# A change to a kernel

A Trainium2 kernel in Tile for eight cores. Each change is traced through the code before it is run; then its result is given, and at the end why.

## The kernel

This version passes the check below. Lines that stand in the diff are not repeated here, as marked.

~~~python
import concourse.bass as bass
from concourse import mybir
ALU = mybir.AluOpType
AF = mybir.ActivationFunctionType
AX = mybir.AxisListType
BF = mybir.dt.bfloat16
F32 = mybir.dt.float32
NB = 8
FALLBACK_OVER = 128
N_ACT = 11
N_POOL = [0] * 8
def input_shard_spec():
# ... lines 13 to 41 stand in the diff
    k.Wm = mat("L1_gnn_Wm", 2)
    k.bi = row("L1_gnn_bi")
# ... lines 44 to 50 stand in the diff
    k.w3 = mat("L3_gnn_w3_w", 1)
    k.w4 = mat("L3_gnn_w4_w", 1)
# ... lines 53 to 59 stand in the diff
    ps = k.gps([128, n, 128], BF)
    for i, s in enumerate(src_aps):
        nc.tensor.transpose(ps[:, i, :], s, k.ident[:])
    t = k.const.tile([128, n, 128], BF, name=name)
    nc.vector.tensor_copy(t[:], ps[:])
    return t
def prep0(k):
    nc, sb = k.nc, k.const
    k.ident = sb.tile([128, 128], BF, name="ident")
    nc.gpsimd.memset(k.ident[:], 1.0)
# ... lines 70 to 76 stand in the diff
    a = k.adj
    t = transp(k, [a[:, 0, 0:128], a[:, 1, 0:128], a[:, 0, 128:256], a[:, 1, 128:256]], "adjT")
    k.adjT = t[:].rearrange("p (t s) n -> p t (s n)", t=2)
    k.Wp = sb.tile([128, 2, 256], BF, name="Wp")
    nc.vector.tensor_scalar(k.Wp[:], k.adjT, 0.0, None, op0=ALU.max)
    k.Wn = sb.tile([128, 2, 256], BF, name="Wn_")
    nc.vector.tensor_scalar(k.Wn[:], k.adjT, 0.0, -1.0, op0=ALU.min, op1=ALU.mult)
    k.D = sb.tile([128, 128], BF, name="D")
    nc.vector.tensor_copy(k.D[:], k.ident[:])
    nc.vector.tensor_tensor(k.D[:, 1:128], k.ident[:, 1:128], k.ident[:, 0:127], op=ALU.subtract)
    k.tri = sb.tile([128, 128], BF, name="tri")
    nc.gpsimd.memset(k.tri[:], 1.0)
    nc.gpsimd.affine_select(out=k.tri[:], in_=k.tri[:], compare_op=ALU.is_gt, fill=0.0, base=0, pattern=[[1, 128]], channel_multiplier=-1)
    k.iota = sb.tile([128, 256], F32, name="iota")
    nc.gpsimd.iota(k.iota[:], pattern=[[1, 256]], base=0, channel_multiplier=0, allow_small_or_imprecise_dtypes=True)
    k.eidx = sb.tile([128, 2], F32, name="eidx")
    nc.gpsimd.iota(k.eidx[:], pattern=[[128, 2]], base=0, channel_multiplier=1, allow_small_or_imprecise_dtypes=True)
    k.Z = sb.tile([128, 2, 63], BF, name="Z")
    nc.vector.memset(k.Z[:], 0.0)
    k.ab = sb.tile([128, 2, 2], BF, name="ab")
    nc.vector.tensor_copy(k.ab[:, :, 0], k.a[:])
# ... lines 98 to 104 stand in the diff
    mt = sb.tile([128, 2, 256], F32, name="mt")
    nc.vector.tensor_scalar(mt[:], k.adjT, 0.0, 0.0025, op0=ALU.is_equal, op1=ALU.mult)
    nc.vector.scalar_tensor_tensor(k.maskT[:], k.adjT, 0.5, mt[:], op0=ALU.mult, op1=ALU.add)
    k.We1 = sb.tile([128, 256], BF, name="We1")
    nc.vector.tensor_copy(k.We1[:], k.We[:, 0, 0:1].to_broadcast([128, 256]))
    k.We2 = sb.tile([128, 128], BF, name="We2")
    nc.vector.tensor_copy(k.We2[:], k.We[:, 1, 0:1].to_broadcast([128, 128]))
    k.beh = sb.tile([128, 1], F32, name="beh")
    nc.vector.tensor_scalar(k.beh[:], k.be[:], 0.5, None, op0=ALU.mult)
    qk = transp(k, [k.q[:, 0, :], k.k[:, 0, :]], "qkT")
    gp = k.gps([128, 128], F32)
    nc.tensor.matmul(gp[:], qk[:, 0, :], qk[:, 1, :], start=True, stop=True)
    k.G = sb.tile([128, 128], BF, name="G")
    nc.vector.tensor_copy(k.G[:], gp[:])
    k.WT = sb.tile([128, 3, 128], BF, name="WT")
    for i, w in enumerate((k.w3, k.w4, k.w5)):
        ps = k.gps([128, 128], F32)
        nc.tensor.matmul(ps[:], w[:, 0, 0:128], k.ident[:], start=True, stop=False)
        nc.tensor.matmul(ps[:], w[:, 0, 128:256], k.ident[:], start=False, stop=True)
        nc.vector.tensor_copy(k.WT[:, i, :], ps[:])
    ut = transp(k, [k.u3[:, 0, :], k.u5[:, 0, :]], "UT")
    k.U3T = ut[:, 0, :]
    k.U5h = sb.tile([128, 128], BF, name="U5h")
    nc.vector.tensor_scalar(k.U5h[:], ut[:, 1, :], 0.5, None, op0=ALU.mult)
    k.bz = sb.tile([128, 3], F32, name="bz")
    b = k.b3
    nc.vector.tensor_tensor(k.bz[:, 0:1], b[0][:], b[1][:], op=ALU.add)
# ... lines 132 to 163 stand in the diff
    k.h0T = sb.tile([128, 16 * 128], BF, name="h0T")
    st = sb.tile([128, 16, 6], F32, name="st0")
# ... lines 166 to 185 stand in the diff
    for i in range(2):
        nc.vector.tensor_tensor(g1[:, i, :], hT[:, 1024 * i : 1024 * i + 512], hT[:, 1024 * i + 512 : 1024 * i + 1024], op=ALU.max)
    nc.vector.tensor_tensor(g4[:], g1[:, 0, :], g1[:, 1, :], op=ALU.max)
    hm = sb.tile([128, 1], BF, name="hm")
    nc.vector.reduce_max(hm[:], g4[:], axis=AX.X)
    mx = sp.tile([128, 4], F32, name="mx4")
    for w in range(2):
        for c in range(2):
            ps = k.gps([128, 512], F32)
            nc.tensor.matmul(ps[:], k.Wp[:, w, c * 128 : c * 128 + 128], g4[:], start=True, stop=True)
            nc.vector.reduce_max(mx[:, 2 * w + c : 2 * w + c + 1], ps[:], axis=AX.X)
    dn = k.gps([128, 2, 2], F32)
    for c in range(2):
        s = slice(c * 128, c * 128 + 128)
        nc.tensor.matmul(dn[:, c, 0:1], k.Wn[:, 0, s], hm[:], start=True, stop=False)
        nc.tensor.matmul(dn[:, c, 0:1], k.Wn[:, 1, s], hm[:], start=False, stop=True)
        nc.tensor.matmul(dn[:, c, 1:2], k.Wn[:, 1, s], hm[:], start=True, stop=False)
        nc.tensor.matmul(dn[:, c, 1:2], k.Wp[:, 1, s], hm[:], start=False, stop=True)
    V = nc.vector
    f2 = lambda n: sb.tile([128, 2], F32, name=n)
    up, lo, a2, amb, pos, q2, s2 = (f2(n) for n in ("s_up", "s_lo", "s_a2", "s_amb", "s_pos", "s_q2", "s_s2"))
    V.scalar_tensor_tensor(lo[:], dn[:, :, 0], -1.01, k.blin[:], op0=ALU.mult, op1=ALU.add)
    V.tensor_scalar(a2[:], lo[:], 1e-3, None, op0=ALU.is_lt)
    V.tensor_scalar(amb[:], dn[:, :, 1], 0.0, None, op0=ALU.is_gt)
    V.tensor_tensor(a2[:], a2[:], amb[:], op=ALU.mult)
    V.tensor_scalar(s2[:], lo[:], 1e-3, None, op0=ALU.is_ge)
    V.tensor_tensor(up[:], mx[:, 0:2], mx[:, 2:4], op=ALU.add)
    V.scalar_tensor_tensor(up[:], up[:], 1.01, k.blin[:], op0=ALU.mult, op1=ALU.add)
    V.scalar_tensor_tensor(amb[:], up[:], -1e-3, a2[:], op0=ALU.is_gt, op1=ALU.mult)
    ambb = sb.tile([128, 2], BF, name="ambb")
    V.tensor_copy(ambb[:], amb[:])
    pk = k.gps([128, 4], F32)
    nc.tensor.matmul(pk[:, 0:1], k.tri[:], ambb[:, 0:1], start=True, stop=True)
    nc.tensor.matmul(pk[:, 1:2], k.tri[:], ambb[:, 1:2], start=True, stop=False)
    nc.tensor.matmul(pk[:, 1:2], k.ones[:, 0:128], ambb[:, 0:1], start=False, stop=True)
    nc.tensor.matmul(pk[:, 2:3], k.ones[:, 0:128], ambb[:, 0:1], start=True, stop=False)
    nc.tensor.matmul(pk[:, 2:3], k.ones[:, 0:128], ambb[:, 1:2], start=False, stop=True)
    pks = sb.tile([128, 3], F32, name="pks")
    V.tensor_copy(pks[:], pk[:, 0:3])
    k.Ki = sb.tile([1, 1], mybir.dt.int32, name="Ki")
    V.tensor_copy(k.Ki[:], pks[0:1, 2:3])
    V.scalar_tensor_tensor(q2[:], k.eidx[:], pks[:, 2:3], pks[:, 0:2], op0=ALU.add, op1=ALU.subtract)
    V.tensor_tensor(pos[:], pks[:, 0:2], q2[:], op=ALU.subtract)
    V.tensor_tensor(pos[:], pos[:], amb[:], op=ALU.mult)
    V.tensor_tensor(pos[:], pos[:], q2[:], op=ALU.add)
    P = sb.tile([128, 2, 256], BF, name="Pm")
    for c in range(2):
        V.tensor_scalar(P[:, c, :], k.iota[:], pos[:, c : c + 1], None, op0=ALU.is_equal)
    k.WA = sb.tile([128, 2, 256], BF, name="WA")
    wp = k.gps([128, 2, 256], F32)
    for w in range(2):
        for c in range(2):
            nc.tensor.matmul(wp[:, w, :], k.adj[:, c, w * 128 : w * 128 + 128], P[:, c, :], start=(c == 0), stop=(c == 1))
    V.tensor_copy(k.WA[:], wp[:])
    pc = k.gps([128, 2, 2], F32)
    for o in range(2):
        for c in range(2):
            nc.tensor.matmul(pc[:, o, :], P[:, c, o * 128 : o * 128 + 128], k.ab[:, c, :], start=(c == 0), stop=(c == 1))
    pr = k.gps([1, 256], F32)
    for c in range(2):
        nc.tensor.matmul(pr[:], k.blin[:, c : c + 1], P[:, c, :], start=(c == 0), stop=(c == 1))
    V.tensor_copy(k.Z[:, :, 31:32], pc[:, :, 0:1])
    k.nbA = f2("nbA")
    V.tensor_scalar(k.nbA[:], pc[:, :, 1], -1.0, None, op0=ALU.mult)
    k.brow = sb.tile([1, 256], BF, name="brow")
    nc.scalar.activation(k.brow[:], pr[:], AF.Copy)
    V.tensor_scalar(q2[:], pos[:], 127.5, None, op0=ALU.is_ge)
    V.tensor_tensor(q2[:], q2[:], s2[:], op=ALU.mult)
    V.tensor_scalar(a2[:, 0:1], pks[:, 2:3], 128.5, None, op0=ALU.is_lt)
    c2 = sb.tile([128, 2], BF, name="c2")
    V.scalar_tensor_tensor(c2[:], q2[:], a2[:, 0:1], k.a[:], op0=ALU.mult, op1=ALU.mult)
    gp = k.gps([128, 1], F32)
    for c in range(2):
        nc.tensor.matmul(gp[:], k.adj[:, c, 128:256], k.qa[:, c : c + 1], start=(c == 0), stop=False)
    for c in range(2):
        nc.tensor.matmul(gp[:], k.adj[:, c, 128:256], c2[:, c : c + 1], start=False, stop=(c == 1))
# ... lines 262 to 272 stand in the diff
    nc.vector.tensor_copy(v[:], ps[:, 1, :])
    nc.scalar.activation(
        nu[:].rearrange("p (r k) d -> p r k d", k=8),
        ps[:, 0, :].rearrange("p (k r) -> p r k", k=8).unsqueeze(3).to_broadcast([128, 32, 8, 2]),
        AF.Identity, bias=k.nbA[:, o : o + 1], scale=-1.0)
    return v, nu
def maxblock(eng, M, v, nu, r0, R):
    eng.tensor_tensor(
        M[:].rearrange("p i (j d) -> p i j d", d=2),
        v[:].rearrange("p (j d) -> p j d", d=2).unsqueeze(1).to_broadcast([128, R * 8, 128, 2]),
        nu[:, r0 * 8 : r0 * 8 + R * 8, :].unsqueeze(2).to_broadcast([128, R * 8, 128, 2]),
        op=ALU.max)
def contract(k, E, M, o, r0, R, first=False):
    Mv = M[:].rearrange("p (r t g) j -> p r g t j", t=2, g=4)
    for r in range(r0, r0 + R):
        for g in range(4):
            k.nc.tensor.matmul(
                E[32 * g : 32 * g + 32, :, :], k.Z[:, o, 31 - r : 63 - r], Mv[:, r - r0, g, :, :],
# ... lines 291 to 312 stand in the diff
        nc.tensor.matmul(ps[:, t, :], hT[:, t * 128 : t * 128 + 128], k.WA[:, 0, 0:128], start=True, stop=False)
        nc.tensor.matmul(ps[:, t, :], k.ones[0:1, 0:128], k.brow[:, 0:128], start=False, stop=True)
    s.uT = wk.tile([128, 2, 128], BF, tag="uT", name="uT")
    nc.vector.tensor_copy(s.uT[:], ps[:])
    return s
def l0_pairs(k, b, s):
    nc = k.nc
    hT2 = k.h0T[:, 256 * b : 256 * b + 256].unsqueeze(1).to_broadcast([128, 2, 256])
    E = k.eps.tile([128, 2, 256], F32, tag="E", name="E")
# ... lines 322 to 331 stand in the diff
            A = k.afp.tile([128, 4, 256], F32, tag=f"A{t}", name="A")
            for q in range(2):
                nc.tensor.matmul(A[:, 2 * q : 2 * q + 2, :], k.WA[:, 1, 0:128], hT2, start=True, stop=True)
            AFT.append(A)
    D4, I4 = (x[:].rearrange("p (k r) -> p k r", r=32) for x in (k.D, k.ident))
    ra = 32 - na
    rp = ra - npl
    jobs = [(i / max(na, 1), "A", ra + i, 1) for i in range(na)]
    jobs += [(i / max(npl, 1), "P", rp + i, 1) for i in range(npl)]
    nd = (rp + RD - 1) // RD
    jobs += [(i / nd, "D", i * RD, min(RD, rp - i * RD)) for i in range(nd)]
    for _, kind, r, R in sorted(jobs):
        if kind == "A":
            M = k.mpool.tile([128, 8, 256], BF, tag="MA", name="MA")
            for t in range(2):
# ... lines 347 to 354 stand in the diff
            maxblock(nc.vector if kind == "D" else nc.gpsimd, M, s.v, s.nu, r, R)
        contract(k, E, M, 0, r, R)
# ... lines 357 to 362 stand in the diff
    P = wk.tile([128, 2, 256], BF, tag="P", name="P")
    sm = sp.tile([128, 2], F32, tag="sm", name="sm")
    for t in range(2):
        nc.scalar.activation(P[:, t, :], E[:, t, :], AF.Exp, bias=mx[:, t : t + 1], scale=0.8, accum_out=sm[:, t : t + 1])
    nc.vector.reciprocal(sm[:], sm[:])
    nc.vector.tensor_scalar(sm[:], sm[:], 0.5, None, op0=ALU.mult)
    pp = k.gps([128, 2, 256], BF)
    for tj in range(2):
        for ti in range(2):
            nc.tensor.transpose(pp[:, tj, ti * 128 : ti * 128 + 128], P[:, ti, tj * 128 : tj * 128 + 128], k.ident[:])
    PT = wk.tile([128, 2, 256], BF, tag="PT", name="PT")
    nc.vector.tensor_copy(PT[:], pp[:])
    O = k.gps([128, 2, 128], F32)
    for ti in range(2):
        for tj in range(2):
            nc.tensor.matmul(O[:, ti, :], PT[:, tj, ti * 128 : ti * 128 + 128], h[:, tj, :], start=(tj == 0), stop=(tj == 1))
# ... lines 379 to 478 stand in the diff
            for t in range(2):
                nc.tensor.matmul(mps[:, i, :], h[:, 2 * i + t, :], k.adjT[:, t, :], start=(t == 0), stop=(t == 1))
        mT = wk.tile([128, 512], BF, tag="mT", name="mT")
        nc.scalar.activation(mT[:], mps[:].rearrange("p i n -> p (i n)"), AF.Copy)
        tz = []
        for w in (1, 0):
            zp = k.gps([128, 512], F32)
            nc.tensor.matmul(zp[:], k.U3T, hT[:], start=True, stop=False)
            nc.tensor.matmul(zp[:], k.WT[:, w, :], mT[:], start=False, stop=True)
            t_ = wk.tile([128, 512], BF, tag=f"tz{w}", name=f"tz{w}")
            nc.scalar.activation(t_[:], zp[:], AF.Tanh, bias=k.bz[:, w : w + 1], scale=0.5)
            tz.append(t_)
        tr, tzz = tz
        q = wk.tile([128, 512], BF, tag="q", name="q")
        nc.vector.tensor_tensor(q[:], tr[:], hT[:], op=ALU.mult)
        hp = k.gps([128, 512], F32)
        nc.tensor.matmul(hp[:], k.WT[:, 2, :], mT[:], start=True, stop=False)
        nc.tensor.matmul(hp[:], k.U5h[:], hT[:], start=False, stop=False)
        nc.tensor.matmul(hp[:], k.U5h[:], q[:], start=False, stop=True)
        hv = wk.tile([128, 512], BF, tag="hv", name="hv")
        nc.scalar.activation(hv[:], hp[:], AF.Tanh, bias=k.bz[:, 2:3])
        nc.vector.tensor_scalar(tzz[:], tzz[:], 0.5, 0.5, op0=ALU.mult, op1=ALU.add)
        nc.vector.tensor_tensor(hv[:], hv[:], hT[:], op=ALU.subtract)
        nc.vector.tensor_tensor(hv[:], tzz[:], hv[:], op=ALU.mult)
        hT2 = k.st3.tile([128, 512], BF, tag="h3T", name="h3T")
        nc.vector.tensor_tensor(hT2[:], hT[:], hv[:], op=ALU.add)
        hT = hT2
        ps = k.gps([128, 4, 128], BF)
        for t in range(4):
            nc.tensor.transpose(ps[:, t, :], hT[:, t * 128 : t * 128 + 128], k.ident[:])
        if step < 4:
# ... lines 510 to 517 stand in the diff
    ev = k.outp.tile([128, 8, 512], BF, name=f"ev{p}")
    with tc.collective(replica_groups=[list(range(8))], shared_outs=[ev[:]], sems=1) as cc:
        (recv,) = cc.sems
        inc = cc.remote_dma_broadcast_einops(ev[:], y[:], remote_sem=recv, repeat="R p f -> S p R f")
        cc.wait_inc(recv, inc, acquire=[ev[:]])
    ov = out[:, :, :].rearrange("(r q i) (t p) d -> q p r (i t) d", r=8, q=4, i=2, p=128)
    for r in range(8):
        eng = nc.sync if r % 2 == 0 else nc.scalar
        eng.dma_start(out=ov[p][:, r, :, :], in_=ev[:, r, :].rearrange("p (a d) -> p a d", d=128))
def kernel(tc, ins, outs):
    k = K()
# ... lines 529 to 545 stand in the diff
                tc.psum_pool(name="afp", bufs=1, reuse_waits="tile") as k.afp,
                tc.psum_pool(name="gps1", bufs=2, reuse_waits="tile") as gp1,
            ):
                k.gps = lambda shape, dt: gp1.tile(shape, dt, tag="g", name="g")
                s = l0_setup(k, 0)
# ... lines 551 to 564 stand in the diff
~~~

## The check

Each version is built for the chip and then run in the instruction-level simulator with its race detector on. The run must end, and the outputs must be finite and agree with the reference within bounds. A version can fail by a data race, a semaphore race, a deadlock, NaN or inf, wrong values, a read of memory that it has not written, or a refusal by the build. The simulator fills memory that was never written with NaN and refuses most reads of bytes that still belong to an earlier tile. Tile gives a tile its slot at its first write; tiles of one tag take their slots in the order in which the code first writes them, while other ready work may be reordered; a deadlock over slots is found when the kernel is built.

## Change 1, to the kernel above

~~~diff
--- before.py
+++ after.py
@@ -13,29 +13,31 @@
     return {"x": (("core_a", "core_b", "hbm"), None, None)}
 class K:
     pass
-def load_weights(k, ins):
+def load_first(k, ins):
     nc, sb = k.nc, k.const
     k.adj = sb.tile([128, 2, 256], BF, name="adj")
-    nc.sync.dma_start(out=k.adj[:], in_=ins["adj"][:, :].rearrange("(t p) m -> p t m", p=128))
     k.xin = sb.tile([128, 16, 128], BF, name="xin")
     xr = ins["x"][:, :, :].rearrange("b (t p) d -> p (b t) d", p=128)
     for q in range(4):
         eng = nc.sync if q % 2 == 0 else nc.scalar
         eng.dma_start(out=k.xin[:, 4 * q : 4 * q + 4, :], in_=xr[:, 4 * q : 4 * q + 4, :])
-    def col(name, n):
-        t = sb.tile([128, n], BF, name="c_" + name)
-        nc.gpsimd.dma_start(out=t[:], in_=ins[name][:].rearrange("(c p) -> p c", p=128))
-        return t
+    nc.sync.dma_start(out=k.adj[:], in_=ins["adj"][:, :].rearrange("(t p) m -> p t m", p=128))
+    k.blin = col(k, ins, "L0_gnn_b_lin", 2)
+    k.a = col(k, ins, "L0_gnn_a", 2)
+def col(k, ins, name, n):
+    t = k.const.tile([128, n], BF, name="c_" + name)
+    k.nc.sync.dma_start(out=t[:], in_=ins[name][:].rearrange("(c p) -> p c", p=128))
+    return t
+def load_rest(k, ins):
+    nc, sb = k.nc, k.const
     def mat(name, chunks):
         t = sb.tile([128, chunks, ins[name].shape[1]], BF, name="m_" + name)
         nc.sync.dma_start(out=t[:], in_=ins[name][:, :].rearrange("(c p) m -> p c m", p=128))
         return t
     def row(name):
         t = sb.tile([1, 128], BF, name="r_" + name)
-        nc.gpsimd.dma_start(out=t[:], in_=ins[name][:].rearrange("(o m) -> o m", o=1))
+        nc.sync.dma_start(out=t[:], in_=ins[name][:].rearrange("(o m) -> o m", o=1))
         return t
-    k.blin = col("L0_gnn_b_lin", 2)
-    k.a = col("L0_gnn_a", 2)
     k.Wi = mat("L1_gnn_Wi", 1)
     k.We = mat("L1_gnn_We", 2)
     k.Wnn = mat("L1_gnn_Wn", 2)
@@ -44,7 +46,7 @@
     k.bn = row("L1_gnn_bn")
     k.bm = row("L1_gnn_bm")
     k.be = sb.tile([128, 1], BF, name="be")
-    nc.gpsimd.dma_start(out=k.be[:], in_=ins["L1_gnn_be"][:].rearrange("(o m) -> o m", o=1).to_broadcast([128, 1]))
+    nc.sync.dma_start(out=k.be[:], in_=ins["L1_gnn_be"][:].rearrange("(o m) -> o m", o=1).to_broadcast([128, 1]))
     k.q = mat("L2_gnn_q", 1)
     k.k = mat("L2_gnn_k", 1)
     k.v = mat("L2_gnn_v", 1)
@@ -53,7 +55,22 @@
     k.w5 = mat("L3_gnn_w5_w", 1)
     k.u3 = mat("L3_gnn_u3_w", 1)
     k.u5 = mat("L3_gnn_u5_w", 1)
-    k.b3 = [col("L3_gnn_" + n, 1) for n in ("w3_b", "u3_b", "w4_b", "w5_b", "u5_b")]
+    k.b3 = [col(k, ins, "L3_gnn_" + n, 1) for n in ("w3_b", "u3_b", "w4_b", "w5_b", "u5_b")]
+def rsqrt(k, y, v, n, tag):
+    V, sp = k.nc.vector, k.small
+    I32 = mybir.dt.int32
+    w = sp.tile([128, n], F32, tag=tag + "w", name="rw")
+    g = sp.tile([128, n], I32, tag=tag + "g", name="rg")
+    t = sp.tile([128, n], F32, tag=tag + "t", name="rt")
+    V.tensor_scalar(w[:], v, 1e-5, None, op0=ALU.add)
+    V.tensor_scalar(g[:], w[:].bitcast(I32), 1, None, op0=ALU.arith_shift_right)
+    V.tensor_scalar(g[:], g[:], -1.0, float(0x5F3759DF), op0=ALU.mult, op1=ALU.add)
+    z = g[:].bitcast(F32)
+    for it in range(3):
+        V.tensor_tensor(t[:], z, z, op=ALU.mult)
+        V.scalar_tensor_tensor(t[:], t[:], -0.5, w[:], op0=ALU.mult, op1=ALU.mult)
+        V.scalar_tensor_tensor(y, t[:], 1.5, z, op0=ALU.add, op1=ALU.mult)
+        z = y
 def transp(k, src_aps, name):
     nc = k.nc
     n = len(src_aps)
@@ -70,7 +87,7 @@
     nc.gpsimd.affine_select(out=k.ident[:], in_=k.ident[:], compare_op=ALU.is_equal, fill=0.0, base=0, pattern=[[-1, 128]], channel_multiplier=1)
     k.id125 = sb.tile([128, 128], BF, name="id125")
     nc.vector.tensor_scalar(k.id125[:], k.ident[:], 1.25, None, op0=ALU.mult)
-    k.ones = sb.tile([128, 256], BF, name="ones")
+    k.ones = sb.tile([128, 512], BF, name="ones")
     nc.vector.memset(k.ones[:], 1.0)
     k.mhalf = sb.tile([128, 16], F32, name="mhalf")
     nc.vector.memset(k.mhalf[:], -0.5)
@@ -98,7 +115,7 @@
     nc.vector.tensor_copy(k.ab[:, :, 1], k.blin[:])
     k.qa = sb.tile([128, 2], BF, name="qa")
     nc.vector.tensor_scalar(k.qa[:], k.a[:], 0.25, None, op0=ALU.mult)
-    k.X = [sb.tile([128, 2, 128], F32, name=f"X{b}") for b in range(NB)]
+    k.X = [sb.tile([128, 4, 128], F32, name=f"X{p}") for p in range(4)]
 def prep1(k):
     nc, sb = k.nc, k.const
     k.maskT = sb.tile([128, 2, 256], BF, name="maskT")
@@ -132,32 +149,41 @@
     nc.vector.tensor_tensor(k.bz[:, 1:2], b[2][:], b[1][:], op=ALU.add)
     nc.vector.tensor_tensor(k.bz[:, 2:3], b[3][:], b[4][:], op=ALU.add)
     nc.vector.tensor_scalar(k.bz[:, 0:2], k.bz[:, 0:2], 0.5, None, op0=ALU.mult)
-    for b in range(NB):
-        nc.gpsimd.tensor_scalar(k.X[b][:], k.xin[:, 2 * b : 2 * b + 2, :], 0.5, None, op0=ALU.add)
-def layernorm(k, b, h_out):
+    k.LB = sb.tile([128, NB, 512], BF, name="LB")
+    nc.gpsimd.memset(k.LB[:], 0.0)
+    for p in range(4):
+        nc.gpsimd.tensor_scalar(k.X[p][:], k.xin[:, 4 * p : 4 * p + 4, :], 0.5, None, op0=ALU.add)
+def layernorm(k, p, h_out, relu):
     nc, sp = k.nc, k.small
-    X = k.X[b]
-    st = sp.tile([128, 2, 6], F32, tag="st", name="st")
-    mv = sp.tile([128, 2, 2], F32, tag="mv", name="mv")
-    for t in range(2):
-        nc.vector.bn_stats(st[:, t, :], X[:, t, :])
-    for t in range(2):
-        nc.vector.bn_aggr(mv[:, t, :], st[:, t, :])
-    rs = sp.tile([128, 2], F32, tag="rs", name="rs")
+    st = sp.tile([128, 4, 6], F32, tag="st", name="st")
+    mv = sp.tile([128, 4, 2], F32, tag="mv", name="mv")
+    X = k.X[p]
+    for c in range(4):
+        nc.vector.bn_stats(st[:, c, :], X[:, c, :])
+    for c in range(4):
+        nc.vector.bn_aggr(mv[:, c, :], st[:, c, :])
+    rs = sp.tile([128, 4], F32, tag="rs", name="rs")
     nc.gpsimd.tensor_scalar(rs[:], mv[:, :, 1], 1e-5, None, op0=ALU.add)
-    nc.gpsimd.tensor_tensor(rs[:], rs[:], k.mhalf[:, 0:2], op=ALU.pow)
-    nm = sp.tile([128, 2], F32, tag="nm", name="nm")
+    nc.gpsimd.tensor_tensor(rs[:], rs[:], k.mhalf[:, 0:4], op=ALU.pow)
+    if not relu:
+        for c in range(4):
+            eng = nc.vector if c < 3 else nc.gpsimd
+            eng.tensor_scalar(h_out[:, c, :], X[:, c, :], mv[:, c, 0:1], rs[:, c : c + 1], op0=ALU.subtract, op1=ALU.mult)
+        return
+    nm = sp.tile([128, 4], F32, tag="nm", name="nm")
     nc.vector.scalar_tensor_tensor(nm[:], mv[:, :, 0], -1.0, rs[:], op0=ALU.mult, op1=ALU.mult)
-    for t in range(2):
-        nc.scalar.activation(h_out[:, t, :], X[:, t, :], AF.Relu, bias=nm[:, t : t + 1], scale=rs[:, t : t + 1])
-def to_feat(k, h, tag, cp):
+    for c in range(4):
+        nc.scalar.activation(h_out[:, c, :], X[:, c, :], AF.Relu, bias=nm[:, c : c + 1], scale=rs[:, c : c + 1])
+def to_feat(k, h, o, relu):
     nc = k.nc
-    ps = k.gps([128, 2, 128], BF)
-    for t in range(2):
+    ps = k.gps([128, 4, 128], BF)
+    for t in range(4):
         nc.tensor.transpose(ps[:, t, :], h[:, t, :], k.ident[:])
-    o = k.work.tile([128, 256], BF, tag=tag, name=tag)
-    cp(o[:], ps[:].rearrange("p t n -> p (t n)"))
-    return o
+    pf = ps[:].rearrange("p t n -> p (t n)")
+    if relu:
+        nc.vector.tensor_scalar(o, pf, 0.0, None, op0=ALU.max)
+    else:
+        nc.vector.tensor_copy(o, pf)
 def prologue(k):
     nc, sp, sb = k.nc, k.small, k.const
     k.h0 = sb.tile([128, 16, 128], BF, name="h0")
@@ -166,20 +192,20 @@
     mv = sb.tile([128, 16, 2], F32, name="mv0")
     rs = sb.tile([128, 16], F32, name="rs0")
     nm = sb.tile([128, 16], F32, name="nm0")
-    for q in range(4):
-        s = slice(4 * q, 4 * q + 4)
-        for t in range(4 * q, 4 * q + 4):
+    for hf in range(2):
+        s = slice(8 * hf, 8 * hf + 8)
+        for t in range(8 * hf, 8 * hf + 8):
             nc.vector.bn_stats(st[:, t, :], k.xin[:, t, :])
-        for t in range(4 * q, 4 * q + 4):
+        for t in range(8 * hf, 8 * hf + 8):
             nc.vector.bn_aggr(mv[:, t, :], st[:, t, :])
-        nc.gpsimd.tensor_scalar(rs[:, s], mv[:, s, 1], 1e-5, None, op0=ALU.add)
-        nc.gpsimd.tensor_tensor(rs[:, s], rs[:, s], k.mhalf[:, s], op=ALU.pow)
+        rsqrt(k, rs[:, s], mv[:, s, 1], 8, "p")
         nc.vector.scalar_tensor_tensor(nm[:, s], mv[:, s, 0], -1.0, rs[:, s], op0=ALU.mult, op1=ALU.mult)
-        ps = k.gps([128, 4, 128], BF)
-        for t in range(4 * q, 4 * q + 4):
-            nc.scalar.activation(k.h0[:, t, :], k.xin[:, t, :], AF.Relu, bias=nm[:, t : t + 1], scale=rs[:, t : t + 1])
-            nc.tensor.transpose(ps[:, t - 4 * q, :], k.h0[:, t, :], k.ident[:])
-        nc.vector.tensor_copy(k.h0T[:, 512 * q : 512 * q + 512], ps[:].rearrange("p t n -> p (t n)"))
+        for q in (2 * hf, 2 * hf + 1):
+            ps = k.gps([128, 4, 128], BF)
+            for t in range(4 * q, 4 * q + 4):
+                nc.scalar.activation(k.h0[:, t, :], k.xin[:, t, :], AF.Relu, bias=nm[:, t : t + 1], scale=rs[:, t : t + 1])
+                nc.tensor.transpose(ps[:, t - 4 * q, :], k.h0[:, t, :], k.ident[:])
+            nc.vector.tensor_copy(k.h0T[:, 512 * q : 512 * q + 512], ps[:].rearrange("p t n -> p (t n)"))
     hT = k.h0T
     g1 = sb.tile([128, 2, 512], BF, name="g1")
     g4 = sb.tile([128, 512], BF, name="g4")
@@ -262,11 +288,11 @@
     k.gB = sb.tile([128, 2, 128], BF, name="gB")
     V.tensor_copy(k.gB[:, 0, :], gp[:].to_broadcast([128, 128]))
     V.tensor_tensor(k.gB[:, 1, :], gp[:].to_broadcast([128, 128]), k.gB[:, 0, :], op=ALU.subtract)
-def lanes(k, b, o, tag):
-    nc, wk = k.nc, k.work
+def lanes(k, b, o, wk):
+    nc = k.nc
     hT = k.h0T[:, 256 * b : 256 * b + 256]
-    v = wk.tile([128, 256], BF, tag="v" + tag, name="v")
-    nu = wk.tile([128, 256, 2], BF, tag="nu" + tag, name="nu")
+    v = wk.tile([128, 256], BF, tag="v", name="v")
+    nu = wk.tile([128, 256, 2], BF, tag="nu", name="nu")
     ps = k.gps([128, 2, 256], F32)
     for w in range(2):
         nc.tensor.matmul(ps[:, w, :], k.WA[:, w, o * 128 : o * 128 + 128], hT, start=True, stop=True)
@@ -291,22 +317,20 @@
                 start=(first and r == r0), stop=True, tile_position=(0, 32 * g), skip_group_check=not (first and r == r0))
 def overflow(k):
     nc, tc = k.nc, k.tc
-    k.LB = k.const.tile([128, NB, 512], BF, name="LB")
-    nc.gpsimd.memset(k.LB[:], 0.0)
     kv = nc.values_load(k.Ki[0:1, 0:1], min_val=0, max_val=256)
     with tc.If(kv > FALLBACK_OVER):
         for b in range(NB):
-            v, nu = lanes(k, b, 1, "f")
+            v, nu = lanes(k, b, 1, k.fb)
             E = k.gps([128, 2, 256], F32)
             for r0 in range(0, 32, 2):
-                M = k.mpool.tile([128, 16, 256], BF, tag="MD", name="MF")
+                M = k.fb.tile([128, 16, 256], BF, tag="MF", name="MF")
                 maxblock(nc.vector, M, v, nu, r0, 2)
                 contract(k, E, M, 1, r0, 2, first=(r0 == 0))
             nc.vector.tensor_copy(k.LB[:, b, :], E[:].rearrange("p t j -> p (t j)"))
 def l0_setup(k, b):
     nc, wk = k.nc, k.work
     s = K()
-    s.v, s.nu = lanes(k, b, 0, "a")
+    s.v, s.nu = lanes(k, b, 0, k.work)
     hT = k.h0T[:, 256 * b : 256 * b + 256]
     ps = k.gps([128, 2, 128], F32)
     for t in range(2):
@@ -322,10 +346,9 @@
     s.E = E
     Ef = E[:].rearrange("p t j -> p (t j)")
     nc.tensor.matmul(Ef, k.id125[:], k.adj[:].rearrange("p t j -> p (t j)"), start=True, stop=True)
-    nc.tensor.matmul(Ef, k.ident[:], k.LB[:, b, :], start=False, stop=True, skip_group_check=True)
     for i in range(2):
         nc.tensor.matmul(E[:], k.gB[:, i, :], hT2, start=False, stop=True, skip_group_check=True)
-    na, npl, RD = N_ACT, N_POOL[b], 4
+    na, npl, RD = N_ACT, N_POOL[b], 2
     AFT = []
     if na:
         for t in range(2):
@@ -347,8 +370,9 @@
                 tab = I4 if r == ra else D4
                 for q in range(2):
                     nc.tensor.matmul(
-                        AFT[t][:, 2 * q : 2 * q + 2, :], s.uT[:, t, :], tab[:, 2 * q : 2 * q + 2, r : r + 1].to_broadcast([128, 2, 256]),
-                        start=False, stop=True, skip_group_check=True)
+                        AFT[t][:, 2 * q : 2 * q + 2, :], s.uT[64 * q : 64 * q + 64, t, :],
+                        tab[64 * q : 64 * q + 64, 2 * q : 2 * q + 2, r : r + 1].to_broadcast([64, 2, 256]),
+                        tile_position=(64 * q, 0), start=False, stop=True, skip_group_check=True)
                 nc.scalar.activation(M[:, 4 * t : 4 * t + 4, :], AFT[t][:], AF.Relu)
         else:
             M = k.mpool.tile([128, 8 * R, 256], BF, tag="MD", name="M" + kind)
@@ -357,6 +381,7 @@
 def l0_softmax(k, b, s):
     nc, wk, sp = k.nc, k.work, k.small
     E, h = s.E, k.h0[:, 2 * b : 2 * b + 2, :]
+    nc.tensor.matmul(E[:].rearrange("p t j -> p (t j)"), k.ident[:], k.LB[:, b, :], start=False, stop=True, skip_group_check=True)
     mx = sp.tile([128, 2], F32, tag="mx", name="mx")
     nc.vector.reduce_max(mx[:], E[:], axis=AX.X)
     nc.vector.tensor_scalar(mx[:], mx[:], -0.8, None, op0=ALU.mult)
@@ -379,100 +404,105 @@
     T = wk.tile([128, 2, 128], F32, tag="T0", name="T0")
     for t in range(2):
         nc.scalar.activation(T[:, t, :], O[:, t, :], AF.Tanh, scale=sm[:, t : t + 1])
-    nc.vector.scalar_tensor_tensor(k.X[b][:], T[:], 0.5, k.X[b][:], op0=ALU.mult, op1=ALU.add)
+    X = k.X[b // 2][:, 2 * (b % 2) : 2 * (b % 2) + 2, :]
+    nc.vector.scalar_tensor_tensor(X, T[:], 0.5, X, op0=ALU.mult, op1=ALU.add)
 def elu(k, out, z):
     nc, wk = k.nc, k.work
-    m = wk.tile([128, 256], F32, tag="elm", name="elm")
+    m = wk.tile([128, 512], F32, tag="elm", name="elm")
     nc.vector.tensor_scalar(m[:], z, 0.0, None, op0=ALU.min)
     nc.scalar.activation(m[:], m[:], AF.Exp)
     nc.vector.scalar_tensor_tensor(out, m[:], -1.0, z, op0=ALU.add, op1=ALU.max)
-def stage1(k, b):
+def stage1(k, p):
     nc, wk = k.nc, k.work
-    h = wk.tile([128, 2, 128], BF, tag="h1", name="h1")
-    layernorm(k, b, h)
-    hT = to_feat(k, h, "h1T", nc.vector.tensor_copy)
-    z = k.gps([128, 256], F32)
+    h = wk.tile([128, 4, 128], BF, tag="h", name="h1")
+    layernorm(k, p, h, False)
+    hT = wk.tile([128, 512], BF, tag="hT", name="h1T")
+    to_feat(k, h, hT[:], True)
+    z = k.gps([128, 512], F32)
     nc.tensor.matmul(z[:], k.bi[:], k.ones[0:1, :], start=True, stop=False)
     nc.tensor.matmul(z[:], k.Wi[:, 0, :], hT[:], start=False, stop=True)
-    xhT = wk.tile([128, 256], BF, tag="xhT", name="xhT")
+    xhT = wk.tile([128, 512], BF, tag="xhT", name="xhT")
     elu(k, xhT[:], z[:])
-    ps = k.gps([128, 2, 128], BF)
-    for t in range(2):
+    xh = wk.tile([128, 4, 128], BF, tag="xh", name="xh")
+    ps = k.gps([128, 4, 128], BF)
+    for t in range(4):
         nc.tensor.transpose(ps[:, t, :], xhT[:, t * 128 : t * 128 + 128], k.ident[:])
-    xh = wk.tile([128, 2, 128], BF, tag="xh", name="xh")
-    nc.vector.tensor_copy(xh[:], ps[:])
-    S = k.gps([128, 2, 256], F32)
-    for t in range(2):
-        nc.tensor.matmul(S[:, t, :], k.We2[:], xhT[:], start=True, stop=False)
-        nc.tensor.matmul(S[:, t, :], xhT[:, t * 128 : t * 128 + 128], k.We1[:], start=False, stop=True)
-    tt = wk.tile([128, 2, 256], F32, tag="tt", name="tt")
-    nc.scalar.activation(tt[:], S[:], AF.Tanh, bias=k.beh[:], scale=0.5)
-    eT = wk.tile([128, 2, 256], BF, tag="eT", name="eT")
-    nc.vector.scalar_tensor_tensor(eT[:], tt[:], 1.0, k.maskT[:], op0=ALU.add, op1=ALU.mult)
-    ag = k.gps([128, 2, 256], F32)
-    for t in range(2):
-        nc.tensor.matmul(ag[:, 0, :], xh[:, t, :], eT[:, t, :], start=(t == 0), stop=(t == 1))
-    for t in range(2):
-        nc.tensor.matmul(ag[:, 1, :], k.ones[:, 0:128], eT[:, t, :], start=(t == 0), stop=(t == 1))
-    agT = wk.tile([128, 256], BF, tag="agT", name="agT")
-    nc.scalar.activation(agT[:], ag[:, 0, :], AF.Copy)
-    spT = wk.tile([128, 256], BF, tag="spT", name="spT")
-    nc.vector.tensor_tensor(spT[:], ag[:, 1, :], xhT[:], op=ALU.mult)
-    z2 = k.gps([128, 256], F32)
+    nc.scalar.activation(xh[:], ps[:], AF.Copy)
+    agT = wk.tile([128, 2, 256], BF, tag="agT", name="agT")
+    spT = wk.tile([128, 2, 256], BF, tag="spT", name="spT")
+    for i in range(2):
+        s = slice(256 * i, 256 * i + 256)
+        S = k.gps([128, 2, 256], F32)
+        for t in range(2):
+            o = 256 * i + 128 * t
+            nc.tensor.matmul(S[:, t, :], k.We2[:], xhT[:, s], start=True, stop=False)
+            nc.tensor.matmul(S[:, t, :], xhT[:, o : o + 128], k.We1[:], start=False, stop=True)
+        tt = wk.tile([128, 2, 256], F32, tag="tt", name="tt")
+        nc.scalar.activation(tt[:], S[:], AF.Tanh, bias=k.beh[:], scale=0.5)
+        eT = wk.tile([128, 2, 256], BF, tag="eT", name="eT")
+        nc.vector.scalar_tensor_tensor(eT[:], tt[:], 1.0, k.maskT[:], op0=ALU.add, op1=ALU.mult)
+        ag = k.gps([128, 2, 256], F32)
+        for t in range(2):
+            nc.tensor.matmul(ag[:, 0, :], xh[:, 2 * i + t, :], eT[:, t, :], start=(t == 0), stop=(t == 1))
+        for t in range(2):
+            nc.tensor.matmul(ag[:, 1, :], k.ones[:, 0:128], eT[:, t, :], start=(t == 0), stop=(t == 1))
+        nc.scalar.activation(agT[:, i, :], ag[:, 0, :], AF.Copy)
+        nc.vector.tensor_tensor(spT[:, i, :], ag[:, 1, :], xhT[:, s], op=ALU.mult)
+    z2 = k.gps([128, 512], F32)
     nc.tensor.matmul(z2[:], k.bn[:], k.ones[0:1, :], start=True, stop=False)
-    nc.tensor.matmul(z2[:], k.Wnn[:, 0, :], agT[:], start=False, stop=False)
-    nc.tensor.matmul(z2[:], k.Wnn[:, 1, :], spT[:], start=False, stop=True)
-    rT = wk.tile([128, 256], BF, tag="rT", name="rT")
+    nc.tensor.matmul(z2[:], k.Wnn[:, 0, :], agT[:].rearrange("p i n -> p (i n)"), start=False, stop=False)
+    nc.tensor.matmul(z2[:], k.Wnn[:, 1, :], spT[:].rearrange("p i n -> p (i n)"), start=False, stop=True)
+    rT = wk.tile([128, 512], BF, tag="rT", name="rT")
     elu(k, rT[:], z2[:])
-    y = k.gps([128, 2, 128], F32)
-    for t in range(2):
+    y = k.gps([128, 4, 128], F32)
+    for t in range(4):
         s = slice(t * 128, t * 128 + 128)
         nc.tensor.matmul(y[:, t, :], k.ones[0:1, 0:128], k.bm[:], start=True, stop=False)
         nc.tensor.matmul(y[:, t, :], xhT[:, s], k.Wm[:, 1, :], start=False, stop=False)
         nc.tensor.matmul(y[:, t, :], rT[:, s], k.Wm[:, 0, :], start=False, stop=True)
-    nc.vector.tensor_tensor(k.X[b][:], y[:], k.X[b][:], op=ALU.add)
-def stage2(k, b):
+    nc.vector.tensor_tensor(k.X[p][:], y[:], k.X[p][:], op=ALU.add)
+def stage2(k, p):
     nc, wk, sp = k.nc, k.work, k.small
-    h = wk.tile([128, 2, 128], BF, tag="h2", name="h2")
-    layernorm(k, b, h)
-    hT = to_feat(k, h, "h2T", nc.vector.tensor_copy)
-    g = k.gps([128, 256], F32)
+    h = wk.tile([128, 4, 128], BF, tag="h", name="h2")
+    layernorm(k, p, h, False)
+    hT = wk.tile([128, 512], BF, tag="hT", name="h2T")
+    to_feat(k, h, hT[:], True)
+    g = k.gps([128, 512], F32)
     nc.tensor.matmul(g[:], k.G[:], hT[:], start=True, stop=True)
-    hv = k.gps([128, 2, 128], F32)
-    for t in range(2):
+    gT = wk.tile([128, 512], BF, tag="gT", name="gT")
+    nc.vector.tensor_copy(gT[:], g[:])
+    hv = k.gps([128, 4, 128], F32)
+    for t in range(4):
         nc.tensor.matmul(hv[:, t, :], hT[:, t * 128 : t * 128 + 128], k.v[:, 0, :], start=True, stop=True)
-    gT = wk.tile([128, 256], BF, tag="gT", name="gT")
-    nc.vector.tensor_copy(gT[:], g[:])
-    hvs = wk.tile([128, 2, 129], BF, tag="hvs", name="hvs")
-    nc.vector.memset(hvs[:, :, 128:129], 1.0)
+    hvs = wk.tile([128, 4, 129], BF, tag="hvs", name="hvs")
+    nc.gpsimd.memset(hvs[:, :, 128:129], 1.0)
     nc.scalar.activation(hvs[:, :, 0:128], hv[:], AF.Copy)
-    S = k.gps([128, 2, 256], F32)
-    for t in range(2):
-        nc.tensor.matmul(S[:, t, :], hT[:, t * 128 : t * 128 + 128], gT[:], start=True, stop=True)
-    tt = wk.tile([128, 2, 256], F32, tag="tt2", name="tt2")
-    nc.scalar.activation(tt[:], S[:], AF.Tanh, scale=1.0 / (8.0 * 128.0 ** 0.5))
-    ex = wk.tile([128, 2, 256], BF, tag="ex", name="ex")
-    nc.scalar.activation(ex[:], tt[:], AF.Exp, scale=8.0)
-    at = wk.tile([128, 2, 256], BF, tag="at", name="at")
-    nc.vector.tensor_tensor(at[:], ex[:], k.adjT, op=ALU.mult)
-    y = k.gps([128, 2, 129], F32)
-    for ti in range(2):
-        for tj in range(2):
-            nc.tensor.matmul(y[:, ti, :], at[:, tj, ti * 128 : ti * 128 + 128], hvs[:, tj, :], start=(tj == 0), stop=(tj == 1))
-    rc = sp.tile([128, 2], F32, tag="rc", name="rc")
-    nc.vector.reciprocal(rc[:], y[:, :, 128])
-    for t in range(2):
-        nc.vector.scalar_tensor_tensor(k.X[b][:, t, :], y[:, t, 0:128], rc[:, t : t + 1], k.X[b][:, t, :], op0=ALU.mult, op1=ALU.add)
+    for i in range(2):
+        S = k.gps([128, 2, 256], F32)
+        for t in range(2):
+            o = 256 * i + 128 * t
+            nc.tensor.matmul(S[:, t, :], hT[:, o : o + 128], gT[:, 256 * i : 256 * i + 256], start=True, stop=True)
+        tt = wk.tile([128, 2, 256], F32, tag="tt", name="tt2")
+        nc.scalar.activation(tt[:], S[:], AF.Tanh, scale=1.0 / (8.0 * 128.0 ** 0.5))
+        ex = wk.tile([128, 2, 256], BF, tag="ex", name="ex")
+        nc.scalar.activation(ex[:], tt[:], AF.Exp, scale=8.0)
+        at = wk.tile([128, 2, 256], BF, tag="eT", name="at")
+        nc.vector.tensor_tensor(at[:], ex[:], k.adjT, op=ALU.mult)
+        y = k.gps([128, 2, 129], F32)
+        for ti in range(2):
+            for tj in range(2):
+                nc.tensor.matmul(y[:, ti, :], at[:, tj, ti * 128 : ti * 128 + 128], hvs[:, 2 * i + tj, :], start=(tj == 0), stop=(tj == 1))
+        rc = sp.tile([128, 2], F32, tag="rc", name="rc")
+        nc.vector.reciprocal(rc[:], y[:, :, 128])
+        for t in range(2):
+            X = k.X[p][:, 2 * i + t, :]
+            nc.vector.scalar_tensor_tensor(X, y[:, t, 0:128], rc[:, t : t + 1], X, op0=ALU.mult, op1=ALU.add)
 def stage3(k, p):
     nc, wk = k.nc, k.work
     h = k.st3.tile([128, 4, 128], BF, tag="h3", name="h3")
     hT = k.st3.tile([128, 512], BF, tag="h3T", name="h3T")
-    for i in range(2):
-        layernorm(k, 2 * p + i, h[:, 2 * i : 2 * i + 2, :])
-    ps = k.gps([128, 4, 128], BF)
-    for t in range(4):
-        nc.tensor.transpose(ps[:, t, :], h[:, t, :], k.ident[:])
-    nc.vector.tensor_copy(hT[:], ps[:].rearrange("p t n -> p (t n)"))
+    layernorm(k, p, h, True)
+    to_feat(k, h, hT[:], False)
     for step in range(5):
         mps = k.gps([128, 2, 256], F32)
         for i in range(2):
@@ -510,8 +540,7 @@
             h = k.st3.tile([128, 4, 128], BF, tag="h3", name="h3")
             nc.vector.tensor_copy(h[:], ps[:])
     y = k.outp.tile([128, 512], BF, name=f"y{p}")
-    for i in range(2):
-        nc.vector.tensor_tensor(y[:].rearrange("p (t d) -> p t d", d=128)[:, 2 * i : 2 * i + 2, :], ps[:, 2 * i : 2 * i + 2, :], k.X[2 * p + i][:], op=ALU.add)
+    nc.vector.tensor_tensor(y[:].rearrange("p (t d) -> p t d", d=128), ps[:], k.X[p][:], op=ALU.add)
     return y
 def gather(k, p, y, out):
     nc, tc = k.nc, k.tc
@@ -529,17 +558,15 @@
     k.tc, k.nc = tc, tc.nc
     with (
         tc.tile_pool(name="const", bufs=1) as k.const,
-        tc.tile_pool(name="work", bufs=2) as k.work,
-        tc.tile_pool(name="st3", bufs=5) as k.st3,
         tc.tile_pool(name="small", bufs=6) as k.small,
     ):
-        load_weights(k, ins)
-        with tc.tile_pool(name="mp", bufs=3) as k.mpool:
+        load_first(k, ins)
+        with tc.tile_pool(name="mp", bufs=4) as k.mpool, tc.tile_pool(name="work1", bufs=2) as k.work, tc.tile_pool(name="fb", bufs=1) as k.fb:
             with tc.psum_pool(name="gps0", bufs=8) as gp:
                 k.gps = lambda shape, dt: gp.tile(shape, dt, tag="g", name="g")
                 prep0(k)
+                load_rest(k, ins)
                 prologue(k)
-                overflow(k)
                 prep1(k)
             with (
                 tc.psum_pool(name="eps", bufs=2, reuse_waits="tile") as k.eps,
@@ -551,14 +578,19 @@
                 for b in range(NB):
                     sn = l0_setup(k, b + 1) if b + 1 < NB else None
                     l0_pairs(k, b, s)
+                    if b == 0:
+                        overflow(k)
                     l0_softmax(k, b, s)
                     s = sn
-        with tc.psum_pool(name="gps2", bufs=8, reuse_waits="tile") as gp2, tc.tile_pool(name="outp", bufs=1, reuse_waits="tile") as k.outp:
+        with (
+            tc.psum_pool(name="gps2", bufs=8, reuse_waits="tile") as gp2,
+            tc.tile_pool(name="outp", bufs=1, reuse_waits="tile") as k.outp,
+            tc.tile_pool(name="work", bufs=4, reuse_waits="tile") as k.work,
+            tc.tile_pool(name="st3", bufs=6, reuse_waits="tile") as k.st3,
+        ):
             k.gps = lambda shape, dt: gp2.tile(shape, dt, tag="g", name="g")
-            for b in range(NB):
-                stage1(k, b)
-            for b in range(NB):
-                stage2(k, b)
             for p in range(4):
+                stage1(k, p)
+                stage2(k, p)
                 y = stage3(k, p)
                 gather(k, p, y, outs[0])
~~~

### Trace

1. Hunks, in order.
   - Loads: `load_weights` becomes `load_first`/`load_rest`; `col`, `row` and `be` move from `nc.gpsimd` to `nc.sync`; `rsqrt` is new (tags `pw`, `pg`, `pt`).
   - Preps: `ones` widens to 512; `X` becomes four `[128, 4, 128]` tiles; `LB` is created and cleared in `prep1`.
   - `layernorm`/`to_feat` handle four chunks, ReLU moving after the transpose; `prologue` works in halves.
   - `lanes`/`overflow` use pool `fb`; `overflow` moves into the `b == 0` trip, with PSUM from `gps1` (2 slots).
   - `l0_pairs`: `RD` 4 to 2, the `LB` matmul moves to `l0_softmax`, table matmuls split into 64-row tiles.
   - Stages 1–3 work per pair with new `work`, `st3` and small tags; `kernel` reorders pools and interleaves the stages.

2. Loads. Do early readers name tiles that `load_rest` has not made? `prep0` uses `k.adj`, `k.a` and `k.blin`, all from `load_first`. `prologue` uses `k.xin`, `k.blin`, `k.a`, `k.qa`, `k.ab`, and tables built by `prep0`. `k.We`, `k.be`, `k.q`, `k.w3` and `k.b3` are first read in `prep1`, after `load_rest`. Can the sync queue take these copies? It refuses a cast or accumulate. `mat` already loaded BF tiles through `nc.sync`; the vectors' input dtype is not printed, and a float32 vector would need a cast. Nothing shows the vectors differing from the matrices, so a small doubt stays. The repeated source of `be` is legal as a source.

3. `rsqrt`. `w` is written first, `g` is its bits shifted by 1, then `g * -1.0 + 0x5F3759DF`. The second step runs in fp32, so numbers near 1e9 lose about 6 low bits; as a seed this is a relative error near 1e-5. Each pass computes `t = z*z`, `t = -0.5*t*w`, `y = (t+1.5)*z`: Newton's step. Three passes from a 3.4 % seed reach fp32 accuracy. On later trips `z = y`, so output and input coincide element for element. The shift is on int32 in and out with integer immediate 1; the Trainium skill's page on DVE scalar operands says that bit operations take raw patterns. That the builder encodes the integer as a raw 1 is not printed, a second small doubt.

4. Prologue halves: hf=0 covers 0:8, hf=1 covers 8:16, and `q` is (0,1) then (2,3), with `ps[:, t - 4 * q, :]` in 0..3. All 2048 columns of `h0T` are written.

5. Split table matmuls. Does halving K lose terms? For q, the columns are 64q+r and 64q+32+r. `I4` column c is nonzero only at partition c, inside half q. `D` column c is nonzero at c and c-1. With `N_ACT = 11`, `ra = 21`, and r=21 uses `I4`, so D is used for r=22..31: the lowest c-1 for q=1 is 64+21=85. No term crosses 64. Operands start at partition 64q, matching `tile_position=(64 * q, 0)`; the broadcast shape is `[64, 2, 256]`.

6. Do two row tiles share a bank? The PSUM page warns that different row tiles writing one bank collide. `A` is 4 KiB, two banks; `2 * q : 2 * q + 2` is 512 fp32, so q=0 always writes the first bank and q=1 the second, with A0 and A1 separate. The opening write is a full 128-row matmul into the same banks. First job is (0, "A", 21, 1): A0/q0 follows four full matmuls. A full matmul occupies every row strip, including those of the later tile, and the tensor engine page has matmuls start and finish in program order. The question closes on the array, though a detector could treat full and (64,0) as distinct tiles; that is unprinted.

7. Jobs with `RD = 2`: rp=21, nd=11, i=0 gives rows 0–1, i=5 rows 10–11, i=10 row 20 with R=1. Rows 0..31 are each covered once, and A jobs run 21..31 in ascending order, as the difference table needs. `MD` is 16*256*2 = 8 KiB times 4, `MA` 4 KiB times 4: 48 KiB against 60 before.

8. Moved `overflow`. Slots of `gps1` at the If: `l0_setup(0)` and `l0_setup(1)` have had their tiles evacuated by copies written earlier. Inside, each trip needs `ps` and `E`, two slots. Trip b=0: `ps` frees after `v` and `nu`, `E` after the LB copy; b=1 reuses both; b=7 likewise. The single `MF`, `v` and `nu` slots are freed by accessors inside the same If. The live `E` of image 0 is in `eps`, another bank. No cycle appears. PSUM banks: 2 + 4 + 2 = 8.

9. Is `LB` written before reading? `prep1` clears it on GpSimd, the If may overwrite it, and only then `l0_softmax(0)` reads it. The `LB` matmul has `start=False` after E's opening full-bank `start=True`, so every bit is set and it adds. Addition order changes only fp32 rounding.

10. Layernorm. For `relu=False`, `(X-mean)*rs` with two fp32 pointer scalars is legal on both engines, all in SBUF. `to_feat(..., True)` clamps after transposition, which equals ReLU first. Does any reader need an already clamped `h`? Stages 1 and 2 use only `hT`; stage 3 multiplies with `h` and passes `relu=True`. It closes.

11. Stage 1 per pair. `ones[0:1, :]` is now 512, matching `z` and `z2`. For i=0, s=0:256, o=0,128; for i=1, s=256:512, o=256,384; `xh[:, 2 * i + t, :]` is the matching chunk. `y` is `[128, 4, 128]` fp32, exactly one bank, its four groups run one after another. A later `start` clears bits only, and earlier groups are finished. `elu` tiles have 512 columns.

12. Stage 2. `hvs` gets column 128 from a GpSimd memset and 0:128 from ScalarE: every byte is written. `y[:, :, 128]` is the row sum. `X` slices `2 * i + t` agree with `k.X[b // 2][:, 2 * (b % 2) ...]`, so image 2p+i is chunk pair i. Stage 3's final add uses the whole `X[p]`.

13. Slots: `h3T` takes one plus five tiles per pair, six slots; earlier tiles release as steps proceed. `work` tags shared by stages 1 and 2 (`h`, `hT`, `tt`, `eT`) have equal shapes and four slots. `gps2` has eight banks, with at most a few live.

14. Space late: const about 54 KiB, small about 2.5, work about 20×4=80, st3 12, outp 4×(8+1)=36: near 184 KiB against about 208. It fits.

15. Gather. Each `ev{p}` and `y{p}` is its own tile, p runs 0..3 on every core, and the collective's lines are untouched. Interleaving stages 1 and 2 between gathers adds no new waiter on `recv`.

16. Weighing. No certain fault was found. The riskiest new access is the 64-row matmul pair; it closes on `2 * q : 2 * q + 2`, which keeps the two row tiles in separate banks. Remaining doubts are the builder's handling of the shift immediate, the vectors' dtype, and the If among open PSUM pools. The forecast is a pass.

Verdict before the run: it passes the check (chance of passing: 79 in 100).

### Result

The version passed the check.

## Why change 1 passed

A near version deadlocked:

~~~text
concourse.bass_interp.DeadlockException: Deadlock detected!
Tile E_2418 (needed by I-2419, InstMatmult from kernel.py::348) is waiting for a slot of tag 'E' (without tag= or offset=, a tile's tag is its name) of pool 'eps' (bufs=2); all of that tag's slots are held by E_2141, E_497.
Tile v_749 (needed by I-748, BassTileConditionalBlock from kernel.py::321) is waiting for a slot of tag 'va' of pool 'work1' (bufs=2); only 1 of that tag's slots is held (by v_483), but this control-flow block can't start until as many are free as its body uses.
[cut]
~~~

From that version to this one:

~~~diff
--- before.py
+++ after.py
@@ -289,9 +289,9 @@
     V.tensor_copy(k.gB[:, 0, :], gp[:].to_broadcast([128, 128]))
     V.tensor_tensor(k.gB[:, 1, :], gp[:].to_broadcast([128, 128]), k.gB[:, 0, :], op=ALU.subtract)
-def lanes(k, b, o, tag):
-    nc, wk = k.nc, k.work
+def lanes(k, b, o, wk):
+    nc = k.nc
     hT = k.h0T[:, 256 * b : 256 * b + 256]
-    v = wk.tile([128, 256], BF, tag="v" + tag, name="v")
-    nu = wk.tile([128, 256, 2], BF, tag="nu" + tag, name="nu")
+    v = wk.tile([128, 256], BF, tag="v", name="v")
+    nu = wk.tile([128, 256, 2], BF, tag="nu", name="nu")
     ps = k.gps([128, 2, 256], F32)
     for w in range(2):
@@ -321,8 +321,8 @@
     with tc.If(kv > FALLBACK_OVER):
         for b in range(NB):
-            v, nu = lanes(k, b, 1, "a")
+            v, nu = lanes(k, b, 1, k.fb)
             E = k.gps([128, 2, 256], F32)
             for r0 in range(0, 32, 2):
-                M = k.mpool.tile([128, 16, 256], BF, tag="MD", name="MF")
+                M = k.fb.tile([128, 16, 256], BF, tag="MF", name="MF")
                 maxblock(nc.vector, M, v, nu, r0, 2)
                 contract(k, E, M, 1, r0, 2, first=(r0 == 0))
@@ -331,5 +331,5 @@
     nc, wk = k.nc, k.work
     s = K()
-    s.v, s.nu = lanes(k, b, 0, "a")
+    s.v, s.nu = lanes(k, b, 0, k.work)
     hT = k.h0T[:, 256 * b : 256 * b + 256]
     ps = k.gps([128, 2, 128], F32)
@@ -562,5 +562,5 @@
     ):
         load_first(k, ins)
-        with tc.tile_pool(name="mp", bufs=4) as k.mpool, tc.tile_pool(name="work1", bufs=2) as k.work:
+        with tc.tile_pool(name="mp", bufs=4) as k.mpool, tc.tile_pool(name="work1", bufs=2) as k.work, tc.tile_pool(name="fb", bufs=1) as k.fb:
             with tc.psum_pool(name="gps0", bufs=8) as gp:
                 k.gps = lambda shape, dt: gp.tile(shape, dt, tag="g", name="g")
~~~

The easiest place to break is the If of `overflow`, now run between `l0_pairs(0)` and `l0_softmax(0)`.

The message states the rule: a control-flow block "can't start until as many are free as its body uses". Two lines satisfy it: `lanes(k, b, 1, k.fb)` and `k.fb.tile(..., tag="MF")`. No tile outside the If uses `fb`, so its single `v`, `nu` and `MF` slots are free at entry and recycle among readers inside the block.

The near version drew `v` from tag 'va' of `work1`, shared with `l0_setup`. With two slots, the block needed both; `v_483` held one, likely image 1's tile, since `l0_setup(1)` is written before the If. That tile is released only after `l0_pairs(1)`, whose "MD" tiles come after the If's "MD" tiles in the same shared tag. By the order of first writes within one tag, each side therefore waited for the other; the printed part of the message names only 'va' and 'E', not 'MD'.

The `E` line likely follows from this: `E_497` is probably image 0's, and it frees only in `l0_softmax(0)`, which reads the `LB` that the If may write.

The If still shares `gps1`, whose earlier tiles are all evacuated by copies written before it.

In the kernel before the change, `overflow` ran before any `l0_setup`, with its own tags "vf" and "nuf".

The trace in hindsight. The forecast was right. Step 8 decided it: "The single `MF`, `v` and `nu` slots are freed by accessors inside the same If." It leaves out that no outside tile shares pool `fb` and that the block waits for its slots at entry, so the closing is right but thin, and step 16 names the matmul split as riskiest instead.

Recounted: 48 against 60 KiB, 8 banks, 11 "D" jobs, 184 KiB.

The run settles the vectors' dtype on the sync queue and the shift immediate for the build and simulator only. Step 6 says that the full matmul beside a (64,0) tile in one bank "closes on the array"; the run bears on this for the detector only. Step 13's "at most a few live" was a guess.

To carry over. When a conditional block moves into a software-pipelined loop, check for each tag its body uses that the needed slots are free at entry, and that no holder's release depends on work written after the block that in turn waits for the block.
